# A change to a kernel

A Trainium2 kernel in raw Bass. Each change is traced through the code before it is run; then its result is given, and at the end why.

## The inputs

From the reference program:

~~~python
kernel_name = 'mk_sandwich_d1_jaxref_r8_8b87e7'
~~~

The reference program's inputs, by name, type and shape:

~~~text
L0_attn_hidden_states: float32 [2, 512, 512]
L0_attn_Wq_a: float32 [512, 192]
L0_attn_q_a_ln_w: float32 [192]
L0_attn_Wq_b: float32 [192, 6144]
L0_attn_Wkv_a: float32 [512, 128]
L0_attn_kv_a_ln_w: float32 [64]
L0_attn_Wkv_b: float32 [64, 8192]
L0_attn_Wo: float32 [4096, 512]
L0_ffn_w1q: float32 [1376, 128]
L0_ffn_a1: float32 [2, 512]
L0_ffn_b1: float32 [1376, 2]
L0_ffn_w3q: float32 [1376, 128]
L0_ffn_a3: float32 [2, 512]
L0_ffn_b3: float32 [1376, 2]
L0_ffn_w2q: float32 [512, 344]
L0_ffn_a2: float32 [2, 1376]
L0_ffn_b2: float32 [512, 2]
~~~

## The kernel

This version passes the check below. Parts that the changes do not touch are left out, as marked.

~~~python
import concourse.bass as bass
from concourse import mybir
import numpy as np
F32 = mybir.dt.float32
F32R = mybir.dt.float32r
ALU = mybir.AluOpType
ACT = mybir.ActivationFunctionType
AX = mybir.AxisListType
P = 128
BATCH, SEQ, D = 2, 512, 512
TOK = BATCH * SEQ
TB = TOK // P
QB = SEQ // P
DC = D // P
H, PAIRS = 32, 16
RQ, RKV = 192, 64
NOPE, ROPE, VD = 128, 64, 128
HR = ROPE // 2
LAT = RQ + RKV + ROPE
SCALE = float(NOPE + ROPE) ** -0.5
LN_EPS, RMS_EPS = 1e-5, 1e-6
BIG = 3.0e38
XB = 5
YB = (0, 1, 4)
TQ = (4, XB)
UNITS = 2 * QB
PU = BATCH * UNITS
HID, RANK = 1376, 2
FOLD = 4
W2C = HID // FOLD
RT = (W2C + P - 1) // P
RROWS = [min(P, W2C - P * r) for r in range(RT)]
SQ_COLS = 2 * 2 * P + 2 * RKV + 2 * 2 * ROPE
SV_COLS = 2 * RKV + 2 * D
LORA_SCALE = 0.5
CST_BYTES = 4 * (3 * SEQ + 8)
class Semaphores(dict):
    __getattr__ = dict.__getitem__
class Map:
    def __init__(self, nc, start, end):
        self.nc, self.at, self.end = nc, start, end
    def take(self, name, shape, dt=F32):
        t = self.nc.alloc_sbuf_tensor_at(name, shape, dt, offset=self.at)
        self.at += (4 * int(np.prod(shape[1:])) + 31) // 32 * 32
        assert self.at <= self.end, (name, self.at, self.end)
        return t
def build(nc, x_d, wa_d, lnw_d, cst_d, kcs_d, sq_d, sv_d, w13_d, bs_d, a13_d, a2_d, w2_d, b2_d, out_d):
    wvo_d = nc.dram_tensor("wvo_scratch", [PAIRS, P, D], F32, kind="Internal").ap()
# ... lines 49 to 54 left out
    ot = keep.take("ot", [P, TB, PAIRS, P])
    late = keep.at
    mask = cst[:, 0:SEQ]
    cos1 = cst[:, SEQ:2 * SEQ]
    sin1 = cst[:, 2 * SEQ:3 * SEQ]
    eps = keep_eps
    eps_ln, eps_rms = eps[:, 0:1], eps[:, 1:2]
    att = Map(nc, late, top)
    ql_hi = att.take("ql_hi", [P, 2, TOK], F32R)
    ql_lo = att.take("ql_lo", [P, 2, TOK], F32R)
    sq = att.take("sq", [P, SQ_COLS])
    w1_hi = att.take("w1_hi", [P, 2, P], F32R)
    w1_lo = att.take("w1_lo", [P, 2, P], F32R)
    w2 = att.take("w2", [P, 2, P], F32R)
    kt_hi = att.take("kt_hi", [P, TOK], F32R)
    kt_lo = att.take("kt_lo", [P, TOK], F32R)
    kvn = att.take("kvn", [P, TB, P])
    sv = att.take("sv", [P, SV_COLS])
    qt_hi = att.take("qt_hi", [P, BATCH, 2, SEQ], F32R)
    qt_lo = att.take("qt_lo", [P, BATCH, 2, SEQ], F32R)
    small = att.take("small", [P, 64])
    qrot = att.take("qrot", [P, 2, SEQ])
    qswp = att.take("qswp", [P, 2, SEQ])
    ss = att.take("ss", [P, 2, SEQ])
    pr = att.take("pr", [P, 4, SEQ])
    rb = att.take("rb", [P, QB, 2, RKV])
    rsb = att.take("rsb", [P, SEQ])
    vs = att.take("vs", [P, D])
    pt = att.take("pt", [P, 2, 2, QB, SEQ])
    negmax = small[:, 0:8]
    rsum = small[:, 8:24]
    rinv = small[:, 24:32]
    fir = Map(nc, start + 4 * P + 32 + CST_BYTES, late)
    xa = fir.take("xa", [P, TB, D])
    xn = fir.take("xn", [P, TB, D])
    xt_hi = fir.take("xt_hi", [P, 4, DC, P], F32R)
    xt_lo = fir.take("xt_lo", [P, 4, DC, P], F32R)
    qn = fir.take("qn", [P, TB, 2 * P])
    fi2 = Map(nc, att.at, top)
    wa = fi2.take("wa", [P, DC, LAT])
    wa_hi = fi2.take("wa_hi", [P, DC, LAT], F32R)
# ... lines 96 to 102 left out
    pro = Map(nc, late, top - 4 * 2 * PAIRS * D)
    wv_raw = pro.take("wv_raw", [P, 3, 2, D])
    o_s = pro.take("o_s", [P, 2, 2, PAIRS // 2, P], F32R)
    x1 = pro.take("x1", [P, TB, D])
# ... lines 107 to 114 left out
    st2 = pro.take("st2", [P, 16])
    wv = Map(nc, top - 4 * 2 * PAIRS * D, top).take("wv", [P, PAIRS, 2, D], F32R)
    bs = nc.alloc_sbuf_tensor_at("bs", [96, HID], F32, offset=start + 4 * P + 32)
    ffn = Map(nc, start + 4 * P + 32 + CST_BYTES, late)
# ... lines 119 to 131 left out
    fs_hi = ff2.take("fs_hi", [P, 2, RT, SEQ], F32R)
    fs_lo = ff2.take("fs_lo", [P, 2, RT, SEQ], F32R)
    ff3 = Map(nc, late, late + 28 * 1024)
    wd = ff3.take("wd", [P, RT, D])
    wd_hi = ff3.take("wd_hi", [P, RT, D], F32R)
    wd_lo = ff3.take("wd_lo", [P, RT, D], F32R)
    z2 = ff3.take("z2", [P, 2, D])
    yo = ff3.take("yo", [P, 2, D])
    st3 = ff3.take("st3", [P, 2, 16])
    bank = [nc.alloc_psum_tensor(f"bank{i}", [P, 512], F32) for i in range(8)]
    def turned(u):
        return 2 if u < TB - 1 else 0
    def product(t):
        return t % 2 if t else 6
    def sems(phase, words):
        return Semaphores((n, nc.alloc_semaphore(f"{phase}_{n}")) for n in words.split())
    f = sems("first", """eps_set table_set stats_made_raw ident_zero ident_made wa_in lnw_in cst_in kcs_in stats_made std_made rstd_made xn_made
        x_turned xt_hi_made xt_split wa_hi_made wa_split lat_made squares_summed std_rms_made rstd_rms_made
        qn_made krot_parts kvn_made qk_turned qk_hi_made qk_split""")
    x_in = [nc.alloc_semaphore(f"x_in{t}") for t in range(TB)]
    a = sems("attention", """sq_in sv_in wq_made wq_hi_made wq_split q_made q_rotated pe_added qt_hi_made qt_split
        s_made s_masked exp_made p_turned p_moved o_made rinv_made rb_made r_made r_moved o_scaled
        wvo_made wvo_moved wvo_out""")
    c = sems("projection", """rstd2_made xn2_made wv_in0 wv_in1 wv_in2 wv_hi_made wv_split o_hi_made o_split o_used x1_in w13_in bs_in a13_in
        dve_step act_step std1_made z_made std2_made fold_made y_turned xt2_moved xf_moved lp_made lp_hi_made lp_split""")
    g = sems("forward", """wd_in b2_in a2_in w_hi_made w_split xf_hi_made xf_split bs_hi_made bs_split bs_fixed wd_hi_made wd_split
        gate_made up_made silu_made gu_made la_made fold_added fs_hi_made fs_split l2_hi_made l2_split
        b2_hi_made b2_lo_made b2_split y_made moments_raw moments_made std_made rstd_made shift_made z_made out_made
        out_sent0 out_sent1""")
    xb = x_d.rearrange("b (t p) d -> (b t) p d", p=P)
    ob = out_d.rearrange("b (t p) d -> (b t) p d", p=P)
    block = nc.Block()
    with block:
        @block.sync
        def _(sp):
            sp.dma_start(xa[:, 0, :], xb[0]).then_inc(x_in[0], 16)
# ... lines 168 to 174 left out
                sp.dma_start(xa[:, t, :], xb[t]).then_inc(x_in[t], 16)
            sp.dma_start(cst[:, :], cst_d).then_inc(f.cst_in, 16)
            sp.dma_start(sv[:, :], sv_d[0]).then_inc(a.sv_in, 16)
            with nc.sync.Fori(0, PAIRS - 1) as p:
                sp.wait_ge(a.wq_split, p + 1)
                sp.dma_start(sq[:, :], sq_d[bass.ds(p + 1, 1)].rearrange("a p n -> p (a n)")).then_inc(a.sq_in, 16)
                sp.wait_ge(a.wvo_made, p + 1)
                sp.dma_start(sv[:, :], sv_d[bass.ds(p + 1, 1)].rearrange("a p n -> p (a n)")).then_inc(a.sv_in, 16)
                sp.wait_ge(a.wvo_moved, p + 1)
                sp.dma_start(wvo_d[bass.ds(p, 1)].rearrange("a p n -> p (a n)"), vs[:, :]).then_inc(a.wvo_out, 16)
            sp.wait_ge(a.q_made, 4 * PAIRS)
            for k in range(PAIRS // 2):
                if k == 3:
                    sp.wait_ge(a.wvo_moved, PAIRS)
                    sp.dma_start(wvo_d[PAIRS - 1], vs[:, :]).then_inc(a.wvo_out, 16)
                if k >= 3:
                    sp.wait_ge(c.wv_split, k - 2)
                if k == PAIRS // 2 - 1:
                    sp.wait_ge(a.wvo_out, 16 * PAIRS)
                sp.dma_start(wv_raw[:, k % 3, :, :], wvo_d[2 * k:2 * k + 2].rearrange("a p n -> p a n"))\
                  .then_inc((c.wv_in0, c.wv_in1, c.wv_in2)[k % 3], 16)
            sp.wait_ge(a.o_scaled, 2 * PAIRS)
            sp.dma_start(x1[:, :, :], xb.rearrange("t p d -> p t d")).then_inc(c.x1_in, 16)
            sp.dma_start(w13[:, :, :], w13_d).then_inc(c.w13_in, 16)
            sp.dma_start(a13[:, :, :], a13_d).then_inc(c.a13_in, 16)
            sp.dma_start(bs[:, :], bs_d).then_inc(c.bs_in, 16)
            sp.wait_ge(c.o_used, 2 * TB)
            sp.dma_start(a2[:, :, :, :], a2_d).then_inc(g.a2_in, 16)
            sp.dma_start(wd[:, :, :], w2_d).then_inc(g.wd_in, 16)
# ... lines 204 to 210 left out
        def _(pool):
# ... lines 212 to 215 left out
            for k in range(DC):
                pool.wait_ge(f.wa_hi_made, k + 1)
                nc.gpsimd.tensor_tensor(wa_lo[:, k, :], wa[:, k, :], wa_hi[:, k, :].bitcast(F32), ALU.subtract)\
                  .then_inc(f.wa_split, 1)
            def add_rotated(gi, h, spread_before=None):
                if spread_before is not None:
                    pool.wait_ge(a.rb_made, spread_before)
                pool.wait_ge(a.q_rotated, gi + 1)
                nc.gpsimd.tensor_tensor(qrot[RKV:P, h, :], qrot[RKV:P, h, :], qswp[RKV:P, h, :], ALU.add)\
                  .then_inc(a.pe_added, 1)
            def spread(m, added, first=False):
                pool.wait_ge(a.pe_added, added)
                pool.wait_ge(a.rinv_made, m + 1)
                if not first:
                    pool.wait_ge(a.r_made, m)
                pool.wait_ge(f.kcs_in, 16)
                nc.gpsimd.tensor_copy(rb[:, :, :, :],
                                      rinv.rearrange("p (h i) -> p i h", h=2).unsqueeze(3).to_broadcast([P, QB, 2, RKV]))\
                  .then_inc(a.rb_made, 1)
            def body(p, first=False, last=False):
                for h in range(2):
                    add_rotated(4 * p + 2 + h, h, 2 * p if h == 0 and not first else None)
                spread(2 * p, 4 * p + 4, first)
                if not last:
                    for h in range(2):
                        add_rotated(4 * p + 4 + h, h, 2 * p + 1 if h == 0 else None)
                spread(2 * p + 1, 4 * p + (4 if last else 6))
# ... lines 243 to 248 left out
            for hf in range(2):
                for r in range(RT):
                    n = RROWS[r]
                    for k in range(1, FOLD):
# ... lines 253 to 256 left out
                        nc.gpsimd.tensor_tensor(fs[0:n, hf, r, :], gu[0:n, at(0), :] if k == 1 else fs[0:n, hf, r, :],
                                                gu[0:n, at(k), :], ALU.add).then_inc(g.fold_added, 1)
        @block.scalar
        def _(act):
            def lat_view(t):
                return bank[2 + t % 2]
            def weights_hi(w, first=False):
                act.wait_ge(a.wq_made, w + 1)
                if not first:
                    act.wait_ge(a.q_made, 4 * w)
                pv = bank[XB][:, 0:4 * RKV].rearrange("p (k h n) -> p k h n", k=2, h=2)
                rv = sq[:, SQ_COLS - 4 * ROPE:SQ_COLS].rearrange("p (k h n) -> p k h n", k=2, h=2)
                nc.scalar.activation(w1_hi[:, :, 0:RKV], pv[:, 0], ACT.Copy)
                nc.scalar.activation(w1_hi[:, :, RKV:P], rv[:, 0], ACT.Copy)
                nc.scalar.activation(w2[:, :, 0:RKV], pv[:, 1], ACT.Copy)
                nc.scalar.activation(w2[:, :, RKV:P], rv[:, 1], ACT.Copy).then_inc(a.wq_hi_made, 1)
            def query_hi(gi, b, h, s_done=None):
                act.wait_ge(a.pe_added, gi + 1)
                if s_done is not None:
                    act.wait_ge(a.s_made, s_done)
                nc.scalar.activation(qt_hi[:, b, h, :], qrot[:, h, :], ACT.Copy).then_inc(a.qt_hi_made, 1)
            def exponent(U, k, s_first=False, old=None):
                n = P * (k % QB + 1)
                act.wait_ge(a.s_masked, U + 1)
                if not s_first:
                    act.wait_ge(a.p_turned, U - 3)
                if old is not None:
                    act.wait_ge(a.rinv_made, old)
                nc.scalar.activation(pr[:, k % 4, 0:n], ss[:, k % 2, 0:n], ACT.Exp, bias=negmax[:, k % 8:k % 8 + 1],
                                     scale=-1.0, accum_out=rsum[:, k:k + 1]).then_inc(a.exp_made, 1)
            def move_p(U, k, old=None):
                i, h, b = k % QB, k // QB % 2, k // UNITS
                act.wait_ge(a.p_turned, U + 1)
                if old is not None:
                    act.wait_ge(a.o_made, old)
                nc.scalar.activation(pt[:, b, h, 0:i + 1, i * P:(i + 1) * P],
                                     bank[2 + k % 2][:, 0:(i + 1) * P].rearrange("p (j q) -> p j q", q=P),
                                     ACT.Copy).then_inc(a.p_moved, 1)
            def move_r(m, first=False):
                act.wait_ge(a.r_made, m + 1)
                if not first:
                    act.wait_ge(a.o_scaled, m)
                nc.scalar.activation(rsb[:, :], bank[XB][:, :], ACT.Copy).then_inc(a.r_moved, 1)
            def split_weights(k):
                act.wait_ge((c.wv_in0, c.wv_in1, c.wv_in2)[k % 3], 16 * (k // 3 + 1))
                for q in (2 * k, 2 * k + 1):
                    last = nc.scalar.activation(wv[:, PAIRS - 1 - q, 0, :], wv_raw[:, k % 3, q % 2, :], ACT.Copy)
                last.then_inc(c.wv_hi_made, 1)
            def split_output(t, hh):
                if t:
                    act.wait_ge(c.o_used, 2 * t + hh - 1)
                if hh:
                    act.wait_ge(a.o_scaled, 2 * PAIRS - (1 if t < QB else 0))
                nc.scalar.activation(o_s[:, hh, 0, :, :], ot[:, t, 8 * hh:8 * hh + 8, :], ACT.Copy)\
                  .then_inc(c.o_hi_made, 1)
            def lora_hi(u):
                act.wait_ge(c.lp_made, u + 1)
                nc.scalar.activation(lg[0:96, u * P:(u + 1) * P], bank[4][0:96, 0:P], ACT.Copy,
                                     scale=cst[0:96, 3 * SEQ:3 * SEQ + 1])
                nc.scalar.activation(lu[0:96, u * P:(u + 1) * P], bank[4][0:96, 0:P], ACT.Copy,
                                     scale=cst[0:96, 3 * SEQ + 1:3 * SEQ + 2]).then_inc(c.lp_hi_made, 1)
            def move_turned(u):
                act.wait_ge(c.y_turned, u + 1)
                if u:
                    act.wait_ge(c.lp_made, u)
                nc.scalar.activation(xn2t[:, :, :], bank[turned(u)][:, :].rearrange("p (c n) -> p c n", c=DC), ACT.Copy)
                nc.scalar.activation(xft[:, u * P:(u + 1) * P], bank[3][:, 0:P], ACT.Copy).then_inc(c.xt2_moved, 1)
            def body(p, first=False, last=False):
                for k in range(PU):
                    if last and k == 7:
                        split_output(0, 0)
                    move_p(PU * p + k, k, 2 * p - 1 + k // UNITS if k % UNITS == 0 and not first else None)
                    n = k + 2
                    if n < PU:
                        exponent(PU * p + n, n, first and n < 4, 2 * p if n == UNITS and not first else None)
                    elif not last:
                        exponent(PU * p + n, n - PU, False, 2 * p + 1 if n == PU else None)
                    if k == 1 and not last:
                        weights_hi(p + 1)
                    if k in (2, 4):
                        h = (k - 2) // 2
                        query_hi(4 * p + 2 + h, 1, h, None if first else PU * (p - 1) + UNITS + QB * (h + 1))
                    if k in (10, 12) and not last:
                        h = (k - 10) // 2
                        query_hi(4 * p + 4 + h, 0, h, PU * p + QB * (h + 1))
                    if k == 5 and not first:
                        move_r(2 * p - 1)
                    if k == 12:
                        move_r(2 * p, first)
                    if k == 9:
                        act.wait_ge(a.wvo_made, p + 1)
                        if not first:
                            act.wait_ge(a.wvo_out, 16 * p)
                        nc.scalar.activation(vs[:, :], bank[XB][:, :], ACT.Copy).then_inc(a.wvo_moved, 1)
            act.wait_ge(f.eps_set, 1)
            nc.scalar.activation(eps[:, 2:3], eps_ln, ACT.Sqrt).then_inc(f.table_set, 1)
            def deviation(t):
                act.wait_ge(f.stats_made, t + 1)
                nc.scalar.activation(st1[:, t, 8:9], st1[:, t, 7:8], ACT.Sqrt, bias=eps_ln).then_inc(f.std_made, 1)
            deviation(0)
            for t in range(TB + 4):
                if 0 <= t - 1 < TB:
# ... lines 359 to 362 left out
                    nc.scalar.activation(xt_hi[:, u % 4, :, :], bank[u % 2][:, :].rearrange("p (c n) -> p c n", c=DC),
                                         ACT.Copy).then_inc(f.xt_hi_made, 1)
                if 0 <= t - 3 < TB:
                    u = t - 3
# ... lines 367 to 374 left out
                if 0 <= t - 4 < TB:
# ... lines 376 to 378 left out
                    nc.scalar.activation(ql_hi[:, :, u * P:(u + 1) * P],
                                         tq[:, 0:2 * P].rearrange("p (c n) -> p c n", c=2), ACT.Copy)
                    nc.scalar.activation(kt_hi[:, u * P:(u + 1) * P], tq[:, 2 * P:3 * P], ACT.Copy)\
                      .then_inc(f.qk_hi_made, 1)
                if t == 0:
                    act.wait_ge(f.wa_in, 16)
                    for k in range(DC):
                        nc.scalar.activation(wa_hi[:, k, :], wa[:, k, :], ACT.Copy).then_inc(f.wa_hi_made, 1)
                if t + 1 < TB:
                    deviation(t + 1)
                if t == 4:
                    weights_hi(0, first=True)
                if t in (TB + 2, TB + 3):
                    query_hi(t - TB - 2, 0, t - TB - 2)
            exponent(0, 0, True)
            exponent(1, 1, True)
            body(0, first=True)
            with nc.scalar.Fori(1, PAIRS - 1) as p:
                body(p)
            body(PAIRS - 1, last=True)
            split_output(0, 1)
            act.wait_ge(a.o_made, 2 * PAIRS)
            split_weights(3)
            move_r(2 * PAIRS - 1)
            for k in range(4, PAIRS // 2):
                if k == PAIRS // 2 - 1:
                    act.wait_ge(a.o_scaled, 2 * PAIRS)
                split_weights(k)
            for t in range(TB + 1):
                if 0 < t < TB:
                    split_output(t, 1)
                if 0 <= t - 3 < TB - 2:
                    lora_hi(t - 3)
                if 0 <= t - 2 < TB - 1:
                    u = t - 2
                    move_turned(u)
                if 0 <= t - 1 < TB:
                    u = t - 1
                    act.wait_ge(c.dve_step, 7 * u + 2)
                    nc.scalar.activation(st2[:, 8:9], st2[:, 7:8], ACT.Sqrt, bias=eps_ln).then_inc(c.std1_made, 1)
# ... lines 419 to 425 left out
                if t + 1 < TB:
                    split_output(t + 1, 0)
                if t == 4:
                    act.wait_ge(c.o_used, 6)
                    act.wait_ge(c.o_split, 6)
                    act.wait_ge(c.w13_in, 16)
                if t in (4, 5):
                    nc.scalar.activation(w13_hi[:, t - 4, :], w13[:, t - 4, :], ACT.Copy).then_inc(g.w_hi_made, 1)
                if t == 6:
                    act.wait_ge(c.o_split, 10)
                    act.wait_ge(c.bs_in, 16)
                    nc.scalar.activation(bs_s[:, :], bs[:, :], ACT.Copy).then_inc(g.bs_hi_made, 1)
                    nc.scalar.activation(xf_hi[:, 0:SEQ], xft[:, 0:SEQ], ACT.Copy).then_inc(g.xf_hi_made, 1)
            def down_hi(hf, r):
                n = RROWS[r]
                act.wait_ge(g.fold_added, 3 * (3 * hf + r + 1))
                nc.scalar.activation(fs_hi[0:n, hf, r, :], fs[0:n, hf, r, :], ACT.Copy).then_inc(g.fs_hi_made, 1)
            def lora_down_hi(hf):
                act.wait_ge(g.la_made, RT * (hf + 1))
                nc.scalar.activation(l2[:, hf, :], bank[3][:, :], ACT.Copy, scale=LORA_SCALE).then_inc(g.l2_hi_made, 1)
            for hf in range(2):
                for n in range(12):
# ... lines 448 to 457 left out
                    if G == 3:
                        lora_hi(TB - 1)
                        nc.scalar.activation(xf_hi[:, SEQ:TOK], xft[:, SEQ:TOK], ACT.Copy).then_inc(g.xf_hi_made, 1)
                    if G == 5:
                        act.wait_ge(g.wd_in, 16)
                        nc.scalar.activation(wd_hi[:, :, :], wd[:, :, :], ACT.Copy).then_inc(g.wd_hi_made, 1)
                    if n in (7, 11):
                        down_hi(hf, n // FOLD - 1)
# ... lines 466 to 469 left out
                    if G == 7:
                        act.wait_ge(g.b2_in, 16)
                        nc.scalar.activation(b2_s[:, :], b2[:, :], ACT.Copy).then_inc(g.b2_hi_made, 1)
            down_hi(1, RT - 1)
            lora_down_hi(1)
# ... lines 475 to 482 left out
        def _(dve):
            def weights_lo(w):
                dve.wait_ge(a.wq_hi_made, w + 1)
                pv = bank[XB][:, 0:4 * RKV].rearrange("p (k h n) -> p k h n", k=2, h=2)
                rv = sq[:, SQ_COLS - 4 * ROPE:SQ_COLS].rearrange("p (k h n) -> p k h n", k=2, h=2)
                for cols, src in ((slice(0, RKV), pv), (slice(RKV, P), rv)):
                    nc.vector.tensor_tensor(w1_lo[:, :, cols], src[:, 0], w1_hi[:, :, cols].bitcast(F32), ALU.subtract)
                    last = nc.vector.tensor_tensor(w2[64:P, :, cols], src[64:P, 1], w2[64:P, :, cols].bitcast(F32),
                                                   ALU.subtract)
                last.then_inc(a.wq_split, 1)
            def rotate_swapped(gi, h, first=False):
                dve.wait_ge(a.q_made, gi + 1)
                if not first:
                    dve.wait_ge(a.pe_added, gi - 1)
                G = bank[6 + h]
                nc.vector.tensor_tensor(qswp[64:96, h, :], G[96:128, :], sin1[96:128, :], ALU.mult)
                nc.vector.tensor_tensor(qswp[96:128, h, :], G[64:96, :], sin1[64:96, :], ALU.mult)
            def rotate_own(gi, h, first=False):
                if not first:
                    dve.wait_ge(a.qt_split, gi - 1)
                nc.vector.tensor_tensor(qrot[:, h, :], bank[6 + h][:, :], cos1, ALU.mult).then_inc(a.q_rotated, 1)
            def query_lo(gi, b, h):
                dve.wait_ge(a.qt_hi_made, gi + 1)
                nc.vector.tensor_tensor(qt_lo[:, b, h, :], qrot[:, h, :], qt_hi[:, b, h, :].bitcast(F32), ALU.subtract)\
                  .then_inc(a.qt_split, 1)
            def mask_and_max(U, k, first=False):
                n = P * (k % QB + 1)
                dve.wait_ge(a.s_made, U + 1)
                if not first:
                    dve.wait_ge(a.exp_made, U - 1)
                dve.wait_ge(f.cst_in, 16)
                nc.vector.tensor_tensor_reduce(out=ss[:, k % 2, 0:n], in0=bank[k % 2][:, 0:n], in1=mask[:, SEQ - n:SEQ],
                                               scale=-SCALE, scalar=3.4e38, op0=ALU.add, op1=ALU.min,
                                               accum_out=negmax[:, k % 8:k % 8 + 1]).then_inc(a.s_masked, 1)
            def invert(m, b, first=False):
                dve.wait_ge(a.exp_made, UNITS * (m + 1))
                if not first:
                    dve.wait_ge(a.rb_made, m)
                nc.vector.reciprocal(rinv, rsum[:, UNITS * b:UNITS * (b + 1)]).then_inc(a.rinv_made, 1)
            def scale_o(m, p, b):
                dve.wait_ge(a.r_moved, m + 1)
                dve.wait_ge(a.o_made, m + 1)
                nc.vector.tensor_tensor(ot[:, b * QB:(b + 1) * QB, bass.ds(p, 1), :].rearrange("p t a n -> p t (a n)"),
                                        bank[4][:, :].rearrange("p (t n) -> p t n", t=QB),
                                        rsb[:, :].rearrange("p (t n) -> p t n", t=QB), ALU.mult).then_inc(a.o_scaled, 1)
            def split_weights(k):
                if k < 3:
                    dve.wait_ge((c.wv_in0, c.wv_in1, c.wv_in2)[k], 16)
                    for q in (2 * k, 2 * k + 1):
                        last = nc.vector.tensor_copy(wv[:, PAIRS - 1 - q, 0, :], wv_raw[:, k, q % 2, :])
                    last.then_inc(c.wv_hi_made, 1)
                dve.wait_ge(c.wv_hi_made, k + 1)
                for q in (2 * k, 2 * k + 1):
                    last = nc.vector.tensor_tensor(wv[:, PAIRS - 1 - q, 1, :], wv_raw[:, k % 3, q % 2, :],
                                                   wv[:, PAIRS - 1 - q, 0, :].bitcast(F32), ALU.subtract)
                last.then_inc(c.wv_split, 1)
            def split_output(t, hh):
                dve.wait_ge(c.o_hi_made, 2 * t + hh + 1)
                nc.vector.tensor_tensor(o_s[:, hh, 1, :, :], ot[:, t, 8 * hh:8 * hh + 8, :],
                                        o_s[:, hh, 0, :, :].bitcast(F32), ALU.subtract).then_inc(c.o_split, 1)
            def lora_lo(u):
                dve.wait_ge(c.lp_hi_made, u + 1)
                for k, l in enumerate((lg, lu)):
                    last = nc.vector.scalar_tensor_tensor(l[64:96, u * P:(u + 1) * P], bank[4][64:96, 0:P],
                                                          cst[64:96, 3 * SEQ + k:3 * SEQ + k + 1],
                                                          l[64:96, u * P:(u + 1) * P].bitcast(F32),
                                                          ALU.mult, ALU.subtract)
                last.then_inc(c.lp_split, 1)
            def body(p, first=False, last=False):
                for k in range(PU):
                    if last and k in (7, 9, 10):
                        split_weights((7, 9, 10).index(k))
                    if last and k == 8:
                        split_output(0, 0)
                    n = k + 2
                    if n < PU or not last:
                        mask_and_max(PU * p + n, n % PU)
                    if k == 2 and not last:
                        weights_lo(p + 1)
                    b, r, gi = (1, k, 4 * p + 2) if k < UNITS else (0, k - UNITS, 4 * p + 4)
                    if k < UNITS or not last:
                        if r == 1:
                            rotate_swapped(gi + 1, 1)
                        if r in (0, 2):
                            rotate_own(gi + r // 2, r // 2)
                        if r in (3, 5):
                            query_lo(gi + r // 2 - 1, b, r // 2 - 1)
                        if r == 7 and not last:
                            rotate_swapped(gi + 2, 0)
                    if k == 6 and not first:
                        scale_o(2 * p - 1, p - 1, 1)
                    if k == 13:
                        scale_o(2 * p, p, 0)
                    if k == 7:
                        invert(2 * p, 0, first)
                    if k == 15:
                        invert(2 * p + 1, 1)
            nc.vector.memset(eps_ln, LN_EPS)
            nc.vector.memset(eps_rms, RMS_EPS).then_inc(f.eps_set, 1)
            def moments(t):
                dve.wait_ge(x_in[t], 16)
                nc.vector.bn_stats(st1[:, t, 0:6], xa[:, t, :]).then_inc(f.stats_made_raw, 1)
                dve.wait_ge(f.stats_made_raw, t + 1)
                nc.vector.bn_aggr(st1[:, t, 6:8], st1[:, t, 0:6]).then_inc(f.stats_made, 1)
            def normalise(t):
                dve.wait_ge(f.std_made, t + 1)
                nc.vector.reciprocal(st1[:, t, 9:10], st1[:, t, 8:9]).then_inc(f.rstd_made, 1)
                dve.wait_ge(f.rstd_made, t + 1)
                nc.vector.tensor_scalar(xn[:, t, :], xa[:, t, :], st1[:, t, 6:7], st1[:, t, 9:10],
                                        ALU.subtract, ALU.mult).then_inc(f.xn_made, 1)
            moments(0)
            for t in range(TB + 4):
                if 0 <= t - 2 < TB:
                    u = t - 2
                    dve.wait_ge(f.xt_hi_made, u + 1)
                    nc.vector.tensor_tensor(xt_lo[:, u % 4, :, :], bank[u % 2][:, :].rearrange("p (c n) -> p c n", c=DC),
                                            xt_hi[:, u % 4, :, :].bitcast(F32), ALU.subtract).then_inc(f.xt_split, 1)
                if 0 <= t - 3 < TB:
                    u = t - 3
# ... lines 602 to 628 left out
                if 0 <= t - 4 < TB:
# ... lines 630 to 632 left out
                    nc.vector.tensor_tensor(ql_lo[:, :, u * P:(u + 1) * P],
                                            tq[:, 0:2 * P].rearrange("p (c n) -> p c n", c=2),
                                            ql_hi[:, :, u * P:(u + 1) * P].bitcast(F32), ALU.subtract)
                    nc.vector.tensor_tensor(kt_lo[:, u * P:(u + 1) * P], tq[:, 2 * P:3 * P],
                                            kt_hi[:, u * P:(u + 1) * P].bitcast(F32), ALU.subtract)\
                      .then_inc(f.qk_split, 1)
                if t == TB:
                    dve.wait_ge(f.cst_in, 16)
                if t in (TB, TB + 1):
                    rotate_swapped(t - TB, t - TB, first=True)
                    rotate_own(t - TB, t - TB, first=True)
                if t in (TB + 2, TB + 3):
                    query_lo(t - TB - 2, 0, t - TB - 2)
            mask_and_max(0, 0, first=True)
            mask_and_max(1, 1, first=True)
            rotate_swapped(2, 0)
            body(0, first=True)
            with nc.vector.Fori(1, PAIRS - 1) as p:
                body(p)
            body(PAIRS - 1, last=True)
            split_output(0, 1)
            split_weights(3)
            scale_o(2 * PAIRS - 1, PAIRS - 1, 1)
            steps = [0]
            def step(ins, sem):
                steps[0] += 1
                ins.then_inc(sem, 1)
                dve.wait_ge(sem, steps[0])
            def statistics(st, src, sem):
                step(nc.vector.bn_stats(st[:, 0:6], src), sem)
                step(nc.vector.bn_aggr(st[:, 6:8], st[:, 0:6]), sem)
            for k in range(4, PAIRS // 2):
                split_weights(k)
            for t in range(TB + 1):
                if 0 <= t - 1 < TB:
                    dve.wait_ge(c.o_used, 2 * t)
                    statistics(st2, bank[product(t - 1)][:, :], c.dve_step)
                if 0 < t < TB:
                    split_output(t, 1)
                if 0 <= t - 3 < TB - 2:
                    lora_lo(t - 3)
                if 0 <= t - 1 < TB:
                    u = t - 1
                    dve.wait_ge(c.std1_made, u + 1)
                    step(nc.vector.reciprocal(st2[:, 9:10], st2[:, 8:9]), c.dve_step)
# ... lines 678 to 680 left out
                    if u == 0:
                        dve.wait_ge(c.x1_in, 16)
                    step(nc.vector.tensor_tensor(x1[:, u, :], x1[:, u, :], xn2[:, :], ALU.add), c.dve_step)
                    statistics(st2, x1[:, u, :], c.dve_step)
                    dve.wait_ge(c.std2_made, u + 1)
                    nc.vector.reciprocal(st2[:, 11:12], st2[:, 8:9]).then_inc(c.rstd2_made, 1)
                    dve.wait_ge(c.rstd2_made, u + 1)
                    nc.vector.tensor_scalar(xn2[:, :], x1[:, u, :], st2[:, 6:7], st2[:, 11:12],
                                            ALU.subtract, ALU.mult).then_inc(c.xn2_made, 1)
                    dve.wait_ge(c.xn2_made, u + 1)
                    if u:
                        dve.wait_ge(c.y_turned, u)
                    nc.vector.tensor_reduce(fold[:, :], xn2[:, :].rearrange("p (c n) -> p n c", c=DC), AX.X, ALU.add)\
                      .then_inc(c.fold_made, 1)
                if t + 1 < TB:
                    split_output(t + 1, 0)
                if t in (4, 5):
                    dve.wait_ge(g.w_hi_made, t - 3)
                    nc.vector.tensor_tensor(w13_lo[:, t - 4, :], w13[:, t - 4, :], w13_hi[:, t - 4, :].bitcast(F32),
                                            ALU.subtract).then_inc(g.w_split, 1)
                if t == 6:
                    dve.wait_ge(g.bs_hi_made, 1)
                    nc.vector.tensor_tensor(bs_s[32:64, :], bs[32:64, :], bs_s[32:64, :].bitcast(F32), ALU.subtract)\
                      .then_inc(g.bs_split, 1)
                    dve.wait_ge(g.xf_hi_made, 1)
                    nc.vector.tensor_tensor(xf_lo[:, 0:SEQ], xft[:, 0:SEQ], xf_hi[:, 0:SEQ].bitcast(F32), ALU.subtract)\
                      .then_inc(g.xf_split, 1)
            def down_lo(hf, r):
                n = RROWS[r]
                dve.wait_ge(g.fs_hi_made, 3 * hf + r + 1)
                nc.vector.tensor_tensor(fs_lo[0:n, hf, r, :], fs[0:n, hf, r, :], fs_hi[0:n, hf, r, :].bitcast(F32),
                                        ALU.subtract).then_inc(g.fs_split, 1)
            def lora_down_lo(hf):
                dve.wait_ge(g.l2_hi_made, hf + 1)
                nc.vector.scalar_tensor_tensor(l2[:, hf, :], bank[3][:, :], cst[:, 3 * SEQ + 2:3 * SEQ + 3],
                                               l2[:, hf, :].bitcast(F32), ALU.mult, ALU.subtract).then_inc(g.l2_split, 1)
            for hf in range(2):
                for n in range(12):
# ... lines 719 to 728 left out
                    if G == 3:
                        lora_lo(TB - 1)
                        dve.wait_ge(g.xf_hi_made, 2)
                        nc.vector.tensor_tensor(xf_lo[:, SEQ:TOK], xft[:, SEQ:TOK], xf_hi[:, SEQ:TOK].bitcast(F32),
                                                ALU.subtract).then_inc(g.xf_split, 1)
                    if G == 6:
                        dve.wait_ge(g.wd_hi_made, 1)
# ... lines 736 to 776 left out
        def _(pe):
            def three(out, w_hi, w_lo, x_hi, x_lo, start, stop):
                nc.tensor.matmul(out, w_hi, x_hi, start=start, stop=False)
                nc.tensor.matmul(out, w_hi, x_lo, start=False, stop=False)
                return nc.tensor.matmul(out, w_lo, x_hi, start=False, stop=stop)
            def absorb_query(w):
                pe.wait_ge(a.sq_in, 16 * (w + 1))
                for k in range(2):
                    for h in range(2):
                        last = nc.tensor.matmul(bank[XB][:, (2 * k + h) * RKV:(2 * k + h + 1) * RKV],
                                                sq[:, (2 * h + k) * P:(2 * h + k + 1) * P],
                                                sq[:, 4 * P + h * RKV:4 * P + (h + 1) * RKV], start=True, stop=True)
                last.then_inc(a.wq_made, 1)
            def query(gi, b, h, w=None, first=False):
                if w is not None:
                    pe.wait_ge(a.wq_split, w + 1)
                if not first:
                    pe.wait_ge(a.q_rotated, gi - 1)
                out, tok = bank[6 + h][:, :], slice(b * SEQ, (b + 1) * SEQ)
                three(out, w1_hi[:, h, :], w1_lo[:, h, :], ql_hi[:, 0, tok], ql_lo[:, 0, tok], True, False)
                nc.tensor.matmul(out, w2[:, h, :], ql_hi[:, 1, tok], start=False, stop=False)
                nc.tensor.matmul(out, w2[:, h, :], ql_lo[:, 1, tok], start=False, stop=True).then_inc(a.q_made, 1)
            def scores(U, k, gi, first=False):
                i, h, b = k % QB, k // QB % 2, k // UNITS
                if i == 0:
                    pe.wait_ge(a.qt_split, gi + 1)
                if not first:
                    pe.wait_ge(a.s_masked, U - 1)
                keys = slice(b * SEQ, b * SEQ + (i + 1) * P)
                three(bank[k % 2][:, 0:(i + 1) * P], qt_hi[:, b, h, i * P:(i + 1) * P], qt_lo[:, b, h, i * P:(i + 1) * P],
                      kt_hi[:, keys], kt_lo[:, keys], True, True).then_inc(a.s_made, 1)
            def turn_p(U, k, first=False):
                pe.wait_ge(a.exp_made, U + 1)
                if not first:
                    pe.wait_ge(a.p_moved, U - 1)
                for j in range(k % QB + 1):
                    last = nc.tensor.transpose(bank[2 + k % 2][:, j * P:(j + 1) * P], pr[:, k % 4, j * P:(j + 1) * P],
                                               ident[:, :])
                last.then_inc(a.p_turned, 1)
            def output(m, b, js, first=False):
                if 0 in js:
                    pe.wait_ge(a.p_moved, UNITS * (m + 1))
                    if not first:
                        pe.wait_ge(a.o_scaled, m)
                for j in js:
                    for h in range(2):
                        last = nc.tensor.matmul(bank[4][RKV * h:RKV * (h + 1), j * P:SEQ], kvn[:, QB * b + j, 0:RKV],
                                                pt[:, b, h, j, j * P:SEQ], start=(j == 0), stop=(j == QB - 1),
                                                skip_group_check=True)
                if QB - 1 in js:
                    last.then_inc(a.o_made, 1)
            def turn_r(m):
                pe.wait_ge(a.rb_made, m + 1)
                for i in range(QB):
                    last = nc.tensor.transpose(bank[XB][:, i * P:(i + 1) * P], rb[:, i, :, :].rearrange("p h n -> p (h n)"),
                                               ident[:, :])
                last.then_inc(a.r_made, 1)
            def absorb_output(p):
                pe.wait_ge(a.sv_in, 16 * (p + 1))
                for h in range(2):
                    last = nc.tensor.matmul(bank[XB][RKV * h:RKV * (h + 1), :], sv[:, h * RKV:(h + 1) * RKV],
                                            sv[:, 2 * RKV + h * D:2 * RKV + (h + 1) * D], start=True, stop=True)
                last.then_inc(a.wvo_made, 1)
            def project(t, hh, ks=range(PAIRS // 2)):
                pe.wait_ge(c.o_split, 2 * t + hh + 1)
                if t >= 2 and hh == 0:
                    pe.wait_ge(c.z_made, t - 1)
                for k in ks:
                    q = 8 * hh + k
                    if t == 0 and k % 2 == 0:
                        pe.wait_ge(c.wv_split, q // 2 + 1)
                    last = three(bank[product(t)][:, :], o_s[:, hh, 0, k, :], o_s[:, hh, 1, k, :],
                                 wv[:, PAIRS - 1 - q, 0, :], wv[:, PAIRS - 1 - q, 1, :], q == 0, q == PAIRS - 1)
                if PAIRS // 2 - 1 in ks:
                    last.then_inc(c.o_used, 1)
            def body(p, first=False, last=False):
                for k in range(PU):
                    n = k + 2
                    if n < PU:
                        scores(PU * p + n, n, 4 * p + n // QB)
                    elif not last:
                        scores(PU * p + n, n - PU, 4 * p + 4)
                    if k == 0 and not last:
                        if not first:
                            pe.wait_ge(a.r_moved, 2 * p - 1)
                        absorb_query(p + 1)
                    if k == 1 and not first:
                        output(2 * p - 1, 1, [0])
                    if k == 2 and not first:
                        output(2 * p - 1, 1, [1, 2, 3])
                    if k == 4 and not first:
                        if last:
                            pe.wait_ge(a.r_moved, 2 * p - 1)
                        else:
                            pe.wait_ge(a.wq_split, p + 2)
                        turn_r(2 * p - 1)
                    if k == 8:
                        if first:
                            pe.wait_ge(a.wq_split, p + 2)
                        else:
                            pe.wait_ge(a.r_moved, 2 * p)
                        absorb_output(p)
                    if k in (6, 7) and not last:
                        query(4 * p + 4 + k - 6, 0, k - 6, p + 1)
                    if k == 9:
                        output(2 * p, 0, [0], first)
                    if k == 10:
                        output(2 * p, 0, [1, 2, 3])
                    if last and k in (11, 12, 13, 14, 15):
                        project(0, 0, {11: (0,), 12: (1,), 13: (2,), 14: (3,), 15: (4, 5)}[k])
                    if k == 11:
                        pe.wait_ge(a.wvo_moved, p + 1)
                        turn_r(2 * p)
                    if k in (14, 15) and not last:
                        query(4 * p + 6 + k - 14, 1, k - 14)
                    turn_p(PU * p + k, k, first and k < 2)
            pe.wait_ge(f.ident_made, 1)
            for t in range(TB + 4):
                if 0 <= t - 1 < TB:
                    u = t - 1
                    pe.wait_ge(f.xn_made, u + 1)
                    if u >= 2:
# ... lines 899 to 942 left out
            def turn_y(u):
                pe.wait_ge(c.fold_made, u + 1)
                if u:
                    pe.wait_ge(c.xt2_moved, u)
                for k in range(DC):
                    nc.tensor.transpose(bank[turned(u)][:, k * P:(k + 1) * P], xn2[:, k * P:(k + 1) * P], ident[:, :])
                nc.tensor.transpose(bank[3][:, 0:P], fold[:, :], ident[:, :]).then_inc(c.y_turned, 1)
            def lora_latents(u):
                pe.wait_ge(c.xt2_moved, u + 1)
                if u:
                    pe.wait_ge(c.lp_split, u)
                else:
                    pe.wait_ge(c.a13_in, 16)
                for k in range(DC):
                    last = nc.tensor.matmul(bank[4][0:96, 0:P], a13[:, k, :], xn2t[:, k, :], start=(k == 0), stop=(k == DC - 1))
                last.then_inc(c.lp_made, 1)
# ... lines 959 to 969 left out
            def gate_or_up(which, G, n, hf):
                r, k = n // FOLD, n % FOLD
                rows, j, tok = RROWS[r], k * W2C + r * P, slice(hf * SEQ, (hf + 1) * SEQ)
                out = bank[5 + G % 2 if which == 0 else (7, 2)[G % 2]][0:rows, :]
                three(out, w13_hi[:, which, j:j + rows], w13_lo[:, which, j:j + rows], xf_hi[:, tok], xf_lo[:, tok],
                      True, False)
                return nc.tensor.matmul(out, bs_s[:, j:j + rows], (lg, lu)[which][0:96, tok], start=False, stop=True)
            def lora_down(hf, r):
                G, rows = 12 * hf + 4 * r, RROWS[r]
                pe.wait_ge(g.a2_in, 16)
                pe.wait_ge(g.gu_made, G + 4)
                if hf and r == 0:
                    pe.wait_ge(g.l2_split, 1)
                for k in range(FOLD):
                    last = nc.tensor.matmul(bank[3][32 * k:32 * k + 32, :], a2[0:rows, r, k, :], gu[0:rows, (G + k) % 8, :],
                                            start=(r == 0), stop=(r == RT - 1), tile_position=(0, 32 * k),
                                            skip_group_check=True)
                last.then_inc(g.la_made, 1)
# ... lines 988 to 990 left out
            for hf in range(2):
                for n in range(12):
                    G = 12 * hf + n
# ... lines 994 to 1030 left out
def kernel(**inputs):
    import concourse.bacc as bacc
    from concourse.bass_utils import run_bass_kernel_spmd
    I = {k.removeprefix("L0_"): np.asarray(v) for k, v in inputs.items()}
# ... lines 1035 to 1037 left out
    def put(shape, *parts):
        a = np.zeros(shape, f32)
        for at, v in parts:
            a[at] = v
        return a
# ... lines 1043 to 1089 left out
    args = [nc.dram_tensor(k, v.shape, F32, kind="ExternalInput").ap() for k, v in arrays.items()]
    out = nc.dram_tensor("out", x.shape, F32, kind="ExternalOutput").ap()
# ... lines 1092 to 1095 left out
~~~

## The check

Each version is built for the chip and then run in the instruction-level simulator with its race detector on. The run must end, and the outputs must be finite and agree with the reference within bounds. A version can fail by a data race, a semaphore race, a deadlock, NaN or inf, wrong values, a read of memory that it has not written, or a refusal by the build. The simulator fills memory that was never written with NaN and refuses most reads of bytes that still belong to an earlier tile.

## Change 1, to the kernel above

~~~diff
--- before.py
+++ after.py
@@ -80,6 +80,7 @@
     rb = att.take("rb", [P, QB, 2, RKV])
     rsb = att.take("rsb", [P, SEQ])
     vs = att.take("vs", [P, D])
+    att.at += 32
     pt = att.take("pt", [P, 2, 2, QB, SEQ])
     negmax = small[:, 0:8]
     rsum = small[:, 8:24]
@@ -141,6 +142,8 @@
     bank = [nc.alloc_psum_tensor(f"bank{i}", [P, 512], F32) for i in range(8)]
     def turned(u):
         return 2 if u < TB - 1 else 0
+    def slot(q):
+        return (15, 14, 13, 12, 11, 10, 5, 4, 3, 2, 9, 8, 7, 6, 1, 0)[q]
     def product(t):
         return t % 2 if t else 6
     def sems(phase, words):
@@ -152,7 +155,7 @@
     a = sems("attention", """sq_in sv_in wq_made wq_hi_made wq_split q_made q_rotated pe_added qt_hi_made qt_split
         s_made s_masked exp_made p_turned p_moved o_made rinv_made rb_made r_made r_moved o_scaled
         wvo_made wvo_moved wvo_out""")
-    c = sems("projection", """rstd2_made xn2_made wv_in0 wv_in1 wv_in2 wv_hi_made wv_split o_hi_made o_split o_used x1_in w13_in bs_in a13_in
+    c = sems("projection", """rstd2_made xn2_made wv_in0 wv_in1 wv_in2 wv_copied wv_hi_made wv_split o_hi_made o_split o_used x1_in w13_in bs_in a13_in
         dve_step act_step std1_made z_made std2_made fold_made y_turned xt2_moved xf_moved lp_made lp_hi_made lp_split""")
     g = sems("forward", """wd_in b2_in a2_in w_hi_made w_split xf_hi_made xf_split bs_hi_made bs_split bs_fixed wd_hi_made wd_split
         gate_made up_made silu_made gu_made la_made fold_added fs_hi_made fs_split l2_hi_made l2_split
@@ -184,11 +187,11 @@
                 sp.dma_start(wvo_d[bass.ds(p, 1)].rearrange("a p n -> p (a n)"), vs[:, :]).then_inc(a.wvo_out, 16)
             sp.wait_ge(a.q_made, 4 * PAIRS)
             for k in range(PAIRS // 2):
-                if k == 3:
+                if k == 4:
                     sp.wait_ge(a.wvo_moved, PAIRS)
                     sp.dma_start(wvo_d[PAIRS - 1], vs[:, :]).then_inc(a.wvo_out, 16)
                 if k >= 3:
-                    sp.wait_ge(c.wv_split, k - 2)
+                    sp.wait_ge(c.wv_split, 2 * (k - 2))
                 if k == PAIRS // 2 - 1:
                     sp.wait_ge(a.wvo_out, 16 * PAIRS)
                 sp.dma_start(wv_raw[:, k % 3, :, :], wvo_d[2 * k:2 * k + 2].rearrange("a p n -> p a n"))\
@@ -297,11 +300,10 @@
                 if not first:
                     act.wait_ge(a.o_scaled, m)
                 nc.scalar.activation(rsb[:, :], bank[XB][:, :], ACT.Copy).then_inc(a.r_moved, 1)
-            def split_weights(k):
-                act.wait_ge((c.wv_in0, c.wv_in1, c.wv_in2)[k % 3], 16 * (k // 3 + 1))
-                for q in (2 * k, 2 * k + 1):
-                    last = nc.scalar.activation(wv[:, PAIRS - 1 - q, 0, :], wv_raw[:, k % 3, q % 2, :], ACT.Copy)
-                last.then_inc(c.wv_hi_made, 1)
+            def split_weights(q):
+                act.wait_ge((c.wv_in0, c.wv_in1, c.wv_in2)[q // 2 % 3], 16 * (q // 6 + 1))
+                nc.scalar.activation(wv[:, slot(q), 0, :], wv_raw[:, q // 2 % 3, q % 2, :], ACT.Copy)\
+                  .then_inc(c.wv_hi_made, 1)
             def split_output(t, hh):
                 if t:
                     act.wait_ge(c.o_used, 2 * t + hh - 1)
@@ -323,8 +325,12 @@
                 nc.scalar.activation(xft[:, u * P:(u + 1) * P], bank[3][:, 0:P], ACT.Copy).then_inc(c.xt2_moved, 1)
             def body(p, first=False, last=False):
                 for k in range(PU):
-                    if last and k == 7:
+                    if last and k == 6:
                         split_output(0, 0)
+                    if last and k in (13, 14):
+                        if k == 13:
+                            act.wait_ge(a.o_made, 2 * PAIRS - 1)
+                        split_weights(k - 7)
                     move_p(PU * p + k, k, 2 * p - 1 + k // UNITS if k % UNITS == 0 and not first else None)
                     n = k + 2
                     if n < PU:
@@ -396,14 +402,16 @@
             with nc.scalar.Fori(1, PAIRS - 1) as p:
                 body(p)
             body(PAIRS - 1, last=True)
+            split_weights(8)
+            split_weights(9)
             split_output(0, 1)
-            act.wait_ge(a.o_made, 2 * PAIRS)
-            split_weights(3)
             move_r(2 * PAIRS - 1)
-            for k in range(4, PAIRS // 2):
-                if k == PAIRS // 2 - 1:
+            for q in range(10, PAIRS):
+                if q == 10:
+                    act.wait_ge(a.o_made, 2 * PAIRS)
+                if q == 14:
                     act.wait_ge(a.o_scaled, 2 * PAIRS)
-                split_weights(k)
+                split_weights(q)
             for t in range(TB + 1):
                 if 0 < t < TB:
                     split_output(t, 1)
@@ -525,17 +533,16 @@
                 nc.vector.tensor_tensor(ot[:, b * QB:(b + 1) * QB, bass.ds(p, 1), :].rearrange("p t a n -> p t (a n)"),
                                         bank[4][:, :].rearrange("p (t n) -> p t n", t=QB),
                                         rsb[:, :].rearrange("p (t n) -> p t n", t=QB), ALU.mult).then_inc(a.o_scaled, 1)
-            def split_weights(k):
-                if k < 3:
-                    dve.wait_ge((c.wv_in0, c.wv_in1, c.wv_in2)[k], 16)
-                    for q in (2 * k, 2 * k + 1):
-                        last = nc.vector.tensor_copy(wv[:, PAIRS - 1 - q, 0, :], wv_raw[:, k, q % 2, :])
-                    last.then_inc(c.wv_hi_made, 1)
-                dve.wait_ge(c.wv_hi_made, k + 1)
-                for q in (2 * k, 2 * k + 1):
-                    last = nc.vector.tensor_tensor(wv[:, PAIRS - 1 - q, 1, :], wv_raw[:, k % 3, q % 2, :],
-                                                   wv[:, PAIRS - 1 - q, 0, :].bitcast(F32), ALU.subtract)
-                last.then_inc(c.wv_split, 1)
+            def split_weights(q):
+                raw = wv_raw[:, q // 2 % 3, q % 2, :]
+                if q < 6:
+                    dve.wait_ge((c.wv_in0, c.wv_in1, c.wv_in2)[q // 2], 16)
+                    nc.vector.tensor_copy(wv[:, slot(q), 0, :], raw).then_inc(c.wv_copied, 1)
+                    dve.wait_ge(c.wv_copied, q + 1)
+                else:
+                    dve.wait_ge(c.wv_hi_made, q - 5)
+                nc.vector.tensor_tensor(wv[:, slot(q), 1, :], raw, wv[:, slot(q), 0, :].bitcast(F32), ALU.subtract)\
+                  .then_inc(c.wv_split, 1)
             def split_output(t, hh):
                 dve.wait_ge(c.o_hi_made, 2 * t + hh + 1)
                 nc.vector.tensor_tensor(o_s[:, hh, 1, :, :], ot[:, t, 8 * hh:8 * hh + 8, :],
@@ -550,13 +557,13 @@
                 last.then_inc(c.lp_split, 1)
             def body(p, first=False, last=False):
                 for k in range(PU):
-                    if last and k in (7, 9, 10):
-                        split_weights((7, 9, 10).index(k))
-                    if last and k == 8:
-                        split_output(0, 0)
                     n = k + 2
                     if n < PU or not last:
                         mask_and_max(PU * p + n, n % PU)
+                    if last and k == 7:
+                        split_output(0, 0)
+                    if last and k >= 8:
+                        split_weights(k - 8)
                     if k == 2 and not last:
                         weights_lo(p + 1)
                     b, r, gi = (1, k, 4 * p + 2) if k < UNITS else (0, k - UNITS, 4 * p + 4)
@@ -650,8 +657,9 @@
             with nc.vector.Fori(1, PAIRS - 1) as p:
                 body(p)
             body(PAIRS - 1, last=True)
+            split_weights(8)
+            split_weights(9)
             split_output(0, 1)
-            split_weights(3)
             scale_o(2 * PAIRS - 1, PAIRS - 1, 1)
             steps = [0]
             def step(ins, sem):
@@ -661,8 +669,8 @@
             def statistics(st, src, sem):
                 step(nc.vector.bn_stats(st[:, 0:6], src), sem)
                 step(nc.vector.bn_aggr(st[:, 6:8], st[:, 0:6]), sem)
-            for k in range(4, PAIRS // 2):
-                split_weights(k)
+            for q in range(10, PAIRS):
+                split_weights(q)
             for t in range(TB + 1):
                 if 0 <= t - 1 < TB:
                     dve.wait_ge(c.o_used, 2 * t)
@@ -843,10 +851,10 @@
                     pe.wait_ge(c.z_made, t - 1)
                 for k in ks:
                     q = 8 * hh + k
-                    if t == 0 and k % 2 == 0:
-                        pe.wait_ge(c.wv_split, q // 2 + 1)
+                    if t == 0:
+                        pe.wait_ge(c.wv_split, q + 1)
                     last = three(bank[product(t)][:, :], o_s[:, hh, 0, k, :], o_s[:, hh, 1, k, :],
-                                 wv[:, PAIRS - 1 - q, 0, :], wv[:, PAIRS - 1 - q, 1, :], q == 0, q == PAIRS - 1)
+                                 wv[:, slot(q), 0, :], wv[:, slot(q), 1, :], q == 0, q == PAIRS - 1)
                 if PAIRS // 2 - 1 in ks:
                     last.then_inc(c.o_used, 1)
             def body(p, first=False, last=False):
@@ -883,7 +891,7 @@
                     if k == 10:
                         output(2 * p, 0, [1, 2, 3])
                     if last and k in (11, 12, 13, 14, 15):
-                        project(0, 0, {11: (0,), 12: (1,), 13: (2,), 14: (3,), 15: (4, 5)}[k])
+                        project(0, 0, {11: (0,), 12: (1,), 13: (2,), 14: (3, 4), 15: (5,)}[k])
                     if k == 11:
                         pe.wait_ge(a.wvo_moved, p + 1)
                         turn_r(2 * p)
~~~

### Trace

1. The hunks, in the diff's order.
 - `att.at += 32` moves `pt` and `fi2` up by 32 bytes.
 - `slot(q)` is a new map from pair to `wv` slot, and `wv_copied` is a new semaphore.
 - SP writes pair 15 out at k == 4 instead of 3, and its reuse wait is now `2 * (k - 2)`.
 - ACT `split_weights` goes per pair. `split_output(0, 0)` moves to k == 6, q = 6, 7 move to k = 13, 14, q = 8, 9 go before `split_output(0, 1)`, and the rest come later.
 - DVE `split_weights` goes per pair, q = 0..7 at k = 8..15. `split_output(0, 0)` moves to k == 7, after the mask.
 - PE waits per pair, uses `slot(q)`, and its tail groups become (3, 4) and (5,).

2. Byte map from `late`:
 - `ql_hi` 0, `ql_lo` 8192, `sq` 16384, `w1_hi` 19968, `w1_lo` 20992, `w2` 22016
 - `kt_hi` 23040, `kt_lo` 27136, `kvn` 31232, `sv` 35328, `qt_hi` 39936, `qt_lo` 48128
 - `small` 56320, `qrot` 56576, `qswp` 60672, `ss` 64768, `pr` 68864
 - `rb` 77056, `rsb` 79104, `vs` 81152 to 83200
 - `pt` 83232 to 116000, b=0 ending at 99616.

 `wv` starts at `top` - 65536 with 4096 bytes per slot. `top` is set in left-out lines.

3. Do the slots match `pt`? In the passing code q = 0..5 use slots 15..10 while attention still runs, so slot 10 (`top` - 24576) lay at or above the old end 115968, giving `top` - `late` >= 140544. If the distance is 140576, slot 10 starts exactly at 116000, slots 2..5 are exactly `pt` b=0 (83232..99616) and slots 6..9 exactly b=1. The pad is what produces that match. The Trainium skill's SBUF page puts usable space at about 208 KiB, or 212992. `keep` takes 72256, so the distance 140576 means `top` = `start` + 212832, which is about 208 KiB. The deciding line is left out; the printed numbers fit, but do not prove it.

4. Does `fi2` still fit? It would have 24576 bytes, of which `wa` and `wa_hi` take 10240. The rest is left out and the total cannot be formed; growth is 32 bytes.

5. `slot`: values 15..10, 5, 4, 3, 2, 9, 8, 7, 6, 1, 0 are each used once, all 16 covered. Writers and `project` use the same map.

6. Are q = 6..9 (slots 5..2, `pt` b=0) written too early? At k == 13 ACT does `act.wait_ge(a.o_made, 2 * PAIRS - 1)`, value 31. The 31st increment is `output(30, 0, [1, 2, 3])` at PE k == 10, the last reader of b=0. In the last body `move_p` writes b=0 only at k = 0..7. DVE's low halves wait on `wv_hi_made`, so they inherit the order. No race, given step 3.

7. q = 10..13 (slots 9..6, b=1): ACT waits `o_made` 32 at q == 10, after output(31). Closed. q = 14, 15 (slots 1, 0; 75040..83232) cover `pr[3]`, `rb`, `rsb`, `vs`. Before q == 14 ACT waits `o_scaled` 32, which ends the `rsb` reads; `move_r(31)` waited for `r_made` 32, which ends the `rb` reads; every `p_turned` was waited for in `move_p`. For `vs`, q = 14 waits `wv_in1` >= 48, the load k = 7, issued after `wvo_out` 256. Closed.

8. Load thresholds: q=6: `wv_in0` 32 (loads 0, 3). q=8: `wv_in1` 32 (1, 4). q=10: `wv_in2` 32. q=12: `wv_in0` 48. q=14: `wv_in1` 48. DVE q = 0..5 wait 16 on semaphores 0, 0, 1, 1, 2, 2. All agree.

9. Raw reuse: load 3 waits `wv_split` >= 2, so q = 0, 1 are consumed; load 6 waits 8, covering q = 6, 7 in `wv_raw` slot 0, including ACT's reads, since DVE q = 7 waited `wv_hi_made` 2. Load 7 waits 10. Each load on one semaphore is issued after the previous one was waited for, so increments do not mix. The DMA page warns about two in flight on one semaphore; that does not arise on `wv_in*`. On `wvo_out`, pair 15 is issued after `wvo_moved` 16, which ACT gives after `wvo_out` 240.

10. Is the DRAM data ready when read? Loads 0..6 read pairs 0..13. `q_made` 64 comes after PE k == 11 of p = 14 waited `wvo_moved` 15, which followed `wvo_out` 224, so pairs 0..13 have landed. Load 7 waits 256. Moving pair 15 behind load 3 affects neither.

11. Same-engine hazard on DVE for q < 6: the copy increments `wv_copied`, DVE waits q + 1, then the subtract reads. The vector page says a same-engine read after write needs a semaphore; this one has it. `wv_hi_made` now comes from ACT alone: q=6 waits 1, q=15 waits 10, and there are 10 increments.

12. Is `split_output(0, 0)` too early at ACT k == 6? It writes 12288..16384 (`ql_lo`) and DVE writes 16384..20480 (`sq`, part of `w1_hi`). ACT's `query_hi` at k == 4 waited `pe_added` 64, which implies `q_made` 64, so the readers are done. `ot` pairs 0..7 were scaled long before: `move_r(29)` waited `o_scaled` 29. DVE waits `o_hi_made` 1. `o_s` half 1 at 20480..28672 touches `w1_*`, `w2`, `kt_*`; by then ACT has passed `s_masked` 256. Closed.

13. Could the new order deadlock? DVE k = 7 needs ACT k = 6, which needs `r_made` 30 from PE k = 4 and mask 7 from DVE k = 5. PE k = 11 needs `wv_split` 1 (DVE k = 8), k = 14 needs 5 (DVE k = 12), k = 15 needs 6 (DVE k = 13, before `scale_o(30)`). DVE k = 14 needs ACT k = 13, which needs `o_made` 31 (PE k = 10) and load 3, which needs `wv_split` 2 (DVE k = 9) and no longer waits for `wvo_moved`. ACT's exponent 15 needs mask 15, issued first at DVE k = 13. Load 4 needs `wvo_moved` 16 (ACT k = 9) and `wv_split` 4. No cycle.

14. After the body ACT runs q = 8, 9 before `move_r(31)`. Load 4 depends on nothing later. PE's tail is left out, but the old code needed `move_r(31)` before q = 8 could be split, so `turn_r(31)` already precedes those pairs there; the new waits are met no later than that. DVE's q = 8, 9 precede `scale_o(31)` and need only ACT's q = 8, 9.

15. PE: `wv_split` q + 1 for each q at t == 0; k groups (0), (1), (2), (3, 4), (5) still cover 0..5 once, in order, in bank 6. Named semaphores come to about 122, below the 256 on the core, of which some are reserved. Operands keep their dtypes and partitions.

16. The riskiest new access is ACT's write of slots 5..2 over `pt` b=0 while b=1 is live. It closes through `act.wait_ge(a.o_made, 2 * PAIRS - 1)` and, for the byte boundary, through `att.at += 32`, which leaves the hidden `top` as the only doubt. The forecast is a pass.

Verdict before the run: it passes the check (chance of passing: 88 in 100).

### Result

The version passed the check.

## Why change 1 passed

A near version failed with a semaphore race:

~~~text
SemaphoreRace: Activation (I-853) increments semaphore 165:projection_wv_hi_made from 5 to 6 and is not ordered after DVE (I-1793)'s wait for it >= 5, which can be met by DVE (I-1791) (incremented it to 5) and also by this update: on hardware the wait may pass after either.
~~~

From that version to this one:

~~~diff
--- before.py
+++ after.py
@@ -156,5 +156,5 @@
         s_made s_masked exp_made p_turned p_moved o_made rinv_made rb_made r_made r_moved o_scaled
         wvo_made wvo_moved wvo_out""")
-    c = sems("projection", """rstd2_made xn2_made wv_in0 wv_in1 wv_in2 wv_hi_made wv_split o_hi_made o_split o_used x1_in w13_in bs_in a13_in
+    c = sems("projection", """rstd2_made xn2_made wv_in0 wv_in1 wv_in2 wv_copied wv_hi_made wv_split o_hi_made o_split o_used x1_in w13_in bs_in a13_in
         dve_step act_step std1_made z_made std2_made fold_made y_turned xt2_moved xf_moved lp_made lp_hi_made lp_split""")
     g = sems("forward", """wd_in b2_in a2_in w_hi_made w_split xf_hi_made xf_split bs_hi_made bs_split bs_fixed wd_hi_made wd_split
@@ -538,6 +538,8 @@
                 if q < 6:
                     dve.wait_ge((c.wv_in0, c.wv_in1, c.wv_in2)[q // 2], 16)
-                    nc.vector.tensor_copy(wv[:, slot(q), 0, :], raw).then_inc(c.wv_hi_made, 1)
-                dve.wait_ge(c.wv_hi_made, q + 1)
+                    nc.vector.tensor_copy(wv[:, slot(q), 0, :], raw).then_inc(c.wv_copied, 1)
+                    dve.wait_ge(c.wv_copied, q + 1)
+                else:
+                    dve.wait_ge(c.wv_hi_made, q - 5)
                 nc.vector.tensor_tensor(wv[:, slot(q), 1, :], raw, wv[:, slot(q), 0, :].bitcast(F32), ALU.subtract)\
                   .then_inc(c.wv_split, 1)
~~~

The easiest place to break is the high-half handshake. DVE copies q = 0..5 itself, while ACT copies q = 6..15 and now starts inside the last body at k == 13. ACT's gates there are `act.wait_ge(a.o_made, 2 * PAIRS - 1)`, met from PE k == 10, and `wv_in0` at 32, whose load 3 needs only `wv_split` 2. Neither waits for DVE's q = 4.

In the near version both engines incremented `wv_hi_made`, and DVE waited `q + 1`. The message shows the result: ACT's increment from 5 to 6 is not ordered after DVE's wait for >= 5, likely the one for q = 4. Had ACT's increment come first, that wait could pass before DVE's own copy was complete.

Here DVE's copies increment `wv_copied` and are waited for with `dve.wait_ge(c.wv_copied, q + 1)`. ACT alone increments `wv_hi_made`, waited for with `q - 5`, from 1 to 10. Each wait has one source.

The original kernel shared `wv_hi_made` safely. ACT first incremented it after `act.wait_ge(a.o_made, 2 * PAIRS)`. PE reaches that output only after its body's waits through `wv_split` 3, past DVE's three waits.

The deciding rule, that a wait must not be open to being met by one increment and also by another that is not ordered after the wait, comes from the message. The need for a semaphore in a same-engine read after write comes from the Trainium skill's VectorE page.

On a chip. No chip run of this version is shown, and a pass in the simulator leaves that open.

The trace in hindsight. The forecast was right. Step 11 decided it: the copy's own semaphore, `wv_hi_made` from ACT alone, q = 6 waiting 1 and q = 15 waiting 10 of 10 increments. It gave the facts without naming the race that a shared semaphore would cause, and step 16 ranked the `pt` overlap as riskier.

The recount agrees: `pt` at 83232..116000, `keep` at 72256, 122 semaphores. Step 3 rested on the left-out `top`, step 4 on left-out `fi2` members, and step 14 on PE's left-out tail. The pass settles in the simulator that the build accepts the layout and that neither a race nor a deadlock is reported there. It does not print the value of `top`.

To carry over. When work shared by two engines is moved earlier and both increment one semaphore, check that each wait on it can be met only by the intended engine's increments. Otherwise find the wait that kept the second engine's first increment behind the first engine's last wait, or behind the increments which that wait counts, and see whether the move weakens it.
